# A change to a kernel

A Trainium2 kernel in raw Bass. Each change is traced through the code before it is run; then its result is given, and at the end why.

## The inputs

From the reference program:

~~~python
kernel_name = 'mk_seq_postln_d1_jaxref_r8_3d908b'
~~~

The reference program's inputs, by name, type and shape:

~~~text
L0_attn_x: float32 [4, 1024, 128]
L0_attn_ln_w: float32 [128]
L0_attn_ln_b: float32 [128]
L0_attn_W_in: float32 [128, 512]
L0_attn_conv_w: float32 [256, 1, 4]
L0_attn_conv_b: float32 [256]
L0_attn_W_xproj: float32 [256, 136]
L0_attn_W_dt: float32 [8, 256]
L0_attn_b_dt: float32 [256]
L0_attn_A_log: float32 [256, 64]
L0_attn_D: float32 [256]
L0_attn_W_out: float32 [256, 128]
L0_ffn_router_w: float32 [4, 128, 4]
L0_ffn_router_b: float32 [4, 4]
L0_ffn_ln_g: float32 [4, 4, 128]
L0_ffn_ln_b: float32 [4, 4, 128]
L0_ffn_w1: float32 [4, 4, 128, 512]
L0_ffn_b1: float32 [4, 4, 512]
L0_ffn_w2: float32 [4, 4, 512, 128]
L0_ffn_b2: float32 [4, 4, 128]
~~~

## The kernel

This version passes the check below. Parts that the changes do not touch are left out, as marked.

~~~python
from contextlib import ExitStack
import numpy as np
import concourse.bass as bass
from concourse import mybir
B, L, H = 4, 1024, 128
DI, N, R, KC = 256, 64, 8, 4
NL, E, F = 4, 4, 512
P = 128
HALVES = DI // P
BP = B // 2
TC = 128
NCH = BP * (L // TC)
DB = 128
NBLK = DI // DB
CB = 512 // TC
QD = 2 * CB
NQ = DB // QD
NP = DB // CB
PARTS = 3
RI = 16
ROWS = PARTS * 2 * RI
NRT = NP // RI
CPT = 4
SEG = TC + 1
TS = TC // 64
NT = NCH * TS
TT = 512
NIT = BP * (L // TT)
EPS = 1e-5
IBLK = 544
GT = 4
NG = NT // GT
SLOTS = NCH // BP + 1
def build(nc, x, vecs, chan, a_log, ident, sel, w_in, w_xproj, w_dt, w_out,
# ... lines 35 to 38 left out
    ALU = mybir.AluOpType
    ACT = mybir.ActivationFunctionType
    AX = mybir.AxisListType
    rows_d = nc.dram_tensor("rows_d", (NIT, 2, DI // 64, ROWS, CB, TT), bf16).ap()
    bc_d = nc.dram_tensor("bc_d", (NIT, 2, P, TT), fp32).ap()
    x1_d = nc.dram_tensor("x1_d", (NCH, P, TS, H), fp32).ap()
    u_d = nc.dram_tensor("u_d", (NIT, 2, DI, TT), fp32).ap()
    sz_d = nc.dram_tensor("sz_d", (NIT, 2, DI, TT), fp32).ap()
    ctx = ExitStack()
    with ctx:
        def sb(name, shape, dt=fp32):
            return ctx.enter_context(nc.sbuf_tensor(name, shape, dt))
        def sem(name):
            return ctx.enter_context(nc.semaphore(name))
        PS = ctx.enter_context(nc.psum_tensor("PS", [P, 8, 512], fp32))
# ... lines 54 to 68 left out
        ARENA = 36200
        arena = sb("arena", [P, ARENA])
        BEHIND = 11100
        with nc.sbuf_tensor("behind", [P, BEHIND], fp32) as behind:
# ... lines 73 to 75 left out
        at_, space, limit = [0], [arena], [ARENA]
        def shaped(v, shape):
            if len(shape) == 2:
                v = v.rearrange("p (a b) -> p a b", b=shape[1])
            elif len(shape) == 3:
                v = v.rearrange("p (a b c) -> p a b c", b=shape[1], c=shape[2])
            elif len(shape) == 4:
                v = v.rearrange("p (a b c d) -> p a b c d", b=shape[1], c=shape[2], d=shape[3])
            return v
        def carve(n):
            at_[0] += n
            assert at_[0] <= limit[0], at_[0]
            return space[0][:, at_[0] - n:at_[0]]
        def take(*shape):
            return shaped(carve(int(np.prod(shape))), shape)
        def take_bf16(*shape):
            return shaped(carve(int(np.prod(shape)) // 2).bitcast(bf16), shape)
        at_[0] = 0
        xt = take(2, 4, H)
        xn = take(2, 4, H)
# ... lines 96 to 100 left out
        dtr_s = take(2, TT)
        rest = take(2, 2, HALVES, TT)
        mag, one_p = rest[:, 0], rest[:, 1]
        slip = take(2, HALVES, TT)
        assert at_[0] >= DB * SEG
        part = [[take_bf16(2, HALVES, TT) for _ in range(PARTS)] for _ in range(2)]
        assert at_[0] <= 2 * DB * SEG
        lg = take(2, HALVES, TT)
        rl = take(2, HALVES, TT)
        dd = take(2, 2, HALVES, TT)
        bc_t = take(2, TT)
        win_s = take(4 * P)
# ... lines 113 to 116 left out
        rs_a = take(2, 4)
        at_[0] = 0
        hb = take(2, DB * SEG)
        usz = take(2, HALVES, 2, TC)
        xres = take(TS, H)
        G = take(HALVES, TS * P)
        ysb = take(TS, DI)
        xsum = take(TS, H)
        x1c = take(TS, H)
        st_m = take(TS, 6)
        mv_m = take(TS, 2)
        rs_m = take(TS)
        at_[0] = 0
        space[0], limit[0] = behind, BEHIND
        dA = take(2, QD * SEG)
        dB = take(2, QD * SEG)
        rows = take_bf16(2, 2 * NRT, 512)
        bc = take(2 * 2 * TC)
        sel_t = behind[:, at_[0]:at_[0] + RI * P]
        cd = take(TS * 4, IBLK)
        space[0], limit[0] = arena, ARENA
        at_[0] = 0
        w1_s = take(2, E, F)
        w1g = take(2, E, F)
        w1p = parts_w1[:].rearrange("p (l w e f) -> p l w e f", l=2, w=2, e=E)
        xhT = parts_xh[:].rearrange("p (g w t) -> p g w t", g=2, w=2)
        w2_s = take(2, E * GT, H)
        bias1 = take(2, E * GT)
        X = take(NT, H)
        X1 = take(NT, H)
        xTs = take(2, GT * P)
        xg = take(GT, P)
        xhs = take(GT, P)
        hT = take(2, GT, 512)
        lgt = take(GT, E)
        mx = take(GT)
        ex = take(GT, E)
        sm = take(GT)
        pr = take(GT, E)
        rank = take(GT, E)
        order = take(GT, E, E)
        selp = take(GT, E)
        comb = take(2, GT * E)
        csum = take(2, GT)
        combT = take(2, GT * P)
        st_f = take(GT, 6)
        mv_f = take(GT, 2)
        rs_f = take(GT)
        xo = take(2, GT, H)
        passed = sem("passed")
        a_var = sem("a_var")
        a_rs = sem("a_rs")
        p_var = sem("p_var")
        p_rs = sem("p_rs")
        f_var = sem("f_var")
        f_rs = sem("f_rs")
        o_var = sem("o_var")
        o_rs = sem("o_rs")
        weights = sem("weights")
        a_start = sem("a_start")
        zeroed = sem("zeroed")
        prepared = sem("prepared")
        a_x = [sem(f"a_x{i}") for i in range(2)]
        a_xn = sem("a_xn")
        a_tp = sem("a_tp")
# ... lines 182 to 197 left out
        a_ln = sem("a_ln")
        a_p1 = sem("a_p1")
        a_rest = sem("a_rest")
        a_p2 = sem("a_p2")
        a_p3 = sem("a_p3")
# ... lines 203 to 217 left out
        slot_ready = sem("slot_ready")
        carried = sem("carried")
        y_done = sem("y_done")
        evacuated = sem("evacuated")
        c_spread = sem("c_spread")
        bc_in = sem("bc_in")
        x1_out = sem("x1_out")
        x_in = sem("x_in")
        post_in = sem("post_in")
        post_t = sem("post_t")
# ... lines 228 to 230 left out
        p_link = sem("p_link")
        post_done = sem("post_done")
        f_g = sem("f_g")
        f_bp = sem("f_bp")
        f_bias = sem("f_bias")
        f_xT = sem("f_xT")
        f_xhT = sem("f_xhT")
        f_xTs = sem("f_xTs")
        f_xhTs = sem("f_xhTs")
        f_lg = sem("f_lg")
        f_link = sem("f_link")
        f_rt = sem("f_rt")
        f_cts = sem("f_cts")
        f_h = sem("f_h")
        f_gelu = sem("f_gelu")
        f_y = sem("f_y")
        f_yb = sem("f_yb")
        f_xg = sem("f_xg")
        f_xhu = sem("f_xhu")
        f_upper = sem("f_upper")
        f_wp = sem("f_wp")
        f_xn = sem("f_xn")
        f_lm = sem("f_lm")
        f_cw = sem("f_cw")
        f_ct = sem("f_ct")
        f_cs = sem("f_cs")
        f_x0 = sem("f_x0")
        f_sum = sem("f_sum")
        f_fin = sem("f_fin")
        f_fl = sem("f_fl")
        rows_in = [sem(f"rows_in{i}") for i in range(2)]
        f_w = [sem(f"f_w{i}") for i in range(2)]
        f_out = [sem(f"f_out{i}") for i in range(2)]
        CARRY0, Y0, EV0, POST0, FIN0, DU0, X0, LG0, XH0 = NBLK, 2, 2, 1, 1, 1, 16, 1, 1
        A_STORES = 2 * (2 + 1)
        ROW_STORES = 2 * PARTS * 2
        F_LOADS = 16 * (E + 2)
        FS0, FY0 = NG * E, 2 * NG * E
        P_LINKS = 3
        HIDDEN = (0, 1, 6)
        LEAD = 0
        P_SUM, SUM_PARTS, P_EVACUATE = 4, 24, 30
        P_TURN, Q_GATE, P_PROJECT, Q_STATS, P_STORE = 1, 2, 11, 6, 22
        block = ctx.enter_context(nc.Block())
        def run_layers(eng, begin, step):
            def layer(at_layer, following):
                step(at_layer, 0, 0, None, True)
                with eng.Fori(0, NG // 2 - 1) as g2:
                    for gp in range(2):
                        step(at_layer, g2 * 2 + gp + 1, 1 - gp, None, True)
                step(at_layer, NG - 1, 1, following, following is not None)
            begin((0, 0, 0))
            layer((0, 0, 0), (1, 0, 1))
            with eng.Fori(1, NL // 2) as l2:
                layer((l2 * 2 - 1, l2 - 1, 1), (l2 * 2, l2, 0))
                layer((l2 * 2, l2, 0), (l2 * 2 + 1, l2, 1))
            layer((NL - 1, NL // 2 - 1, 1), None)
        def apart(eng):
            eng.sem_inc(passed, 1)
        def tokens(v, m, s):
            pair, c = m // (NCH // BP), m % (NCH // BP)
            return v[bass.ds(pair * 2, 2), bass.ds(c * TC + s * 64, 64), :].rearrange("b t h -> t b h")
        def load_bc(eng, m):
            for b in range(2):
                eng.dma_start(bc[N * b:N * b + N, bass.ds(m % 2 * 2 * TC, 2 * TC)].rearrange("n (i t) -> n i t", t=TC),
                              bc_d[m // CPT, b, :, bass.ds(m % CPT * TC, TC)].rearrange("(i n) t -> n i t", n=N)
                              ).then_inc(bc_in, 16)
        def load_rows(eng, m, kk):
            for v in range(2):
                for g in range(NRT):
                    eng.dma_start(rows[0:ROWS, kk, v * NRT + g, :].rearrange("r (j t) -> r j t", t=TC),
                                  rows_d[m // CPT, v, kk * NRT + g, :, :, bass.ds(m % CPT * TC, TC)]
                                  ).then_inc(rows_in[kk], 16)
        def seg(v):
            return v.rearrange("p (c s) -> p c s", s=SEG)
        def run_blocks(eng, emit, tail):
            emit(0, 0, 0, 0)
            for kk in range(1, NBLK):
                emit(0, kk, 1, 0)
            with eng.Fori(1, NCH) as m:
                for kk in range(NBLK):
                    emit(m, kk, 1, int(kk == 1))
            tail(NCH - 1)
        @block.sync
        def _(sp):
            for dst, src in ((ident_s[:], ident), (sel_t[0:ROWS, :], sel), (vecs_s[:], vecs),
# ... lines 317 to 320 left out
                             (b1_s[:], b1)):
                sp.dma_start(dst, src).then_inc(weights, 16)
            def load_x(pair, half, bb):
                sp.dma_start(xt[:, bb], x[bass.ds(pair * 2 + bb, 1), half * TT:(half + 1) * TT, :]
                             .rearrange("b (s p) h -> p (b s) h", p=P)).then_inc(a_x[bb], 16)
            for bb in range(2):
                load_x(0, 0, bb)
            with sp.Fori(0, BP) as bp:
                for half in range(2):
# ... lines 330 to 345 left out
                    for bb in range(2):
                        sp.wait_ge(a_p3, 2 * it + bb + 3)
                        apart(sp)
                        for w in range(PARTS):
                            for gl in range(2):
                                r0 = w * 2 * RI + bb * RI
                                sp.dma_start(
                                    rows_d[it].rearrange("v (gh gl) r j t -> gl r j (v gh) t", gl=2)
                                    [gl, r0:r0 + RI].rearrange("i j q t -> (i j) q t"),
                                    part[bb][w][64 * gl:64 * gl + 64].rearrange("p v h t -> p (v h) t")
                                    ).then_inc(a_rows, 16)
            for bb in range(2):
# ... lines 358 to 362 left out
            def emit(m, kk, before, post):
                blk = m * NBLK + kk
                if before:
                    sp.wait_ge(du_ready, (blk - 1) * NP + DU0)
                    apart(sp)
                    if kk == 0:
                        sp.wait_ge(bc_in, 32 * m)
                        apart(sp)
                        load_bc(sp, m)
                    load_rows(sp, m, kk)
                if kk == 1:
                    sp.wait_ge(post_done, m + POST0)
                    apart(sp)
                    for i, dram in enumerate((u_d, sz_d)):
                        for h in range(HALVES):
                            sp.dma_start(usz[:, i, h, :, :], dram[m // CPT, :, h * P:(h + 1) * P,
                                                                  bass.ds(m % CPT * TC, TC)]
                                         .rearrange("b p t -> p b t")).then_inc(post_in, 16)
                    for s in range(TS):
                        sp.dma_start(xres[:, s, :], tokens(x, m, s)).then_inc(post_in, 16)
            run_blocks(sp, emit, lambda m: None)
            sp.wait_ge(carried, NCH * NBLK + CARRY0)
            sp.wait_ge(x1_out, 16 * NCH + X0)
            for dst in (X, X1):
                sp.dma_start(dst.rearrange("p (m s) h -> p m (s h)", s=TS),
                             x1_d.rearrange("m p s h -> p m (s h)")).then_inc(x_in, 16)
            sp.wait_ge(post_done, NCH + POST0)
            with sp.Fori(0, NL // 2) as l2:
                for lp in range(2):
                    l = l2 * 2 + lp
                    sp.wait_ge(f_y, NG * E * (l + 1))
                    sp.dma_start(w1_s[:, lp],
                                 w1[l].rearrange("e h f -> h e f")).then_inc(f_w[lp], 16)
                    for e in range(E):
                        sp.dma_start(w2_s[:, lp, e * GT:(e + 1) * GT], w2[l, e].rearrange("(c p) h -> p c h", p=P)
                                     ).then_inc(f_w[lp], 16)
                    sp.dma_start(b2_s[:, lp], b2[l]).then_inc(f_w[lp], 16)
            with sp.Fori(0, NG // 2) as g2:
                for gp in range(2):
                    g = g2 * 2 + gp
                    sp.wait_ge(f_fin, g + 1 + FIN0)
                    apart(sp)
                    for s in range(GT):
                        sp.dma_start(tokens(out, g * (GT // TS) + s // TS, s % TS), xo[:, gp, s, :]
                                     ).then_inc(f_out[gp], 16)
            sp.wait_ge(f_out[0], 8 * NT + 64)
            sp.wait_ge(f_out[1], 8 * NT + 64)
        @block.gpsimd
        def _(pool):
            nc.gpsimd.memset(xi[:, :, :, 0:KC - 1], 0.0).then_inc(a_pad, 1)
            nc.gpsimd.memset(carry[:], 0.0).then_inc(zeroed, 1)
            nc.gpsimd.memset(neg_half[:], -0.5).then_inc(zeroed, 1)
            nc.gpsimd.memset(euler[:], float(np.e)).then_inc(zeroed, 1)
            pool.wait_ge(zeroed, 3)
            def rsqrt(rs, asked, answered, count):
                pool.wait_ge(asked, count)
                nc.gpsimd.tensor_tensor(rs, rs, neg_half[:, 0:rs.shape[-1]], ALU.pow).then_inc(answered, 1)
                pool.wait_ge(answered, count)
                apart(pool)
            nc.gpsimd.memset(dA, 0.0).then_inc(prepared, 1)
            pool.wait_ge(prepared, 3)
            nc.gpsimd.memset(cd, 0.0).then_inc(zeroed, 1)
            pool.wait_ge(zeroed, 4)
            pool.sem_inc(a_stored, 16)
            pool.sem_inc(a_rows, 16)
            pool.sem_inc(a_p3, 2)
            pool.sem_inc(carried, CARRY0)
            pool.sem_inc(y_done, Y0)
            pool.sem_inc(evacuated, EV0)
            pool.sem_inc(post_done, POST0)
            pool.sem_inc(du_ready, DU0)
            pool.sem_inc(x1_out, X0)
            pool.sem_inc(post_t, 1)
            pool.sem_inc(f_lg, LG0)
            pool.sem_inc(f_xhT, XH0)
            pool.sem_inc(f_y, FY0)
            pool.sem_inc(f_gelu, 3)
            pool.sem_inc(f_fin, FIN0)
            pool.sem_inc(f_out[0], 64)
            pool.sem_inc(f_out[1], 64)
            with pool.Fori(0, BP) as bp:
                for half in range(2):
                    it = bp * 2 + half
                    for bb in range(2):
                        rsqrt(rs_a[:, bb], a_var, a_rs, 2 * it + bb + 1)
                    for bb in range(2):
                        pool.wait_ge(a_p1, 2 * it + bb + 1)
                        nc.gpsimd.tensor_tensor(rest[:, bb], dd[:, bb], part[bb][0], ALU.subtract).then_inc(a_rest, 1)
                    for bb in range(2):
                        pool.wait_ge(a_p2, 2 * it + bb + 1)
                        nc.gpsimd.tensor_tensor(part[bb][2], rest[:, bb], part[bb][1], ALU.subtract).then_inc(a_p3, 1)
            pool.wait_ge(a_p3, 2 * NIT + 2)
            pool.wait_ge(a_end, 4)
            def emit(m, kk, before, post):
                blk = m * NBLK + kk
                if kk == 1:
                    pool.wait_ge(y_done, blk - 1 + Y0)
                    pool.wait_ge(bc_in, 32 * (m + 1))
                    pool.wait_ge(carried, blk + CARRY0)
                    for b in range(2):
                        dst = cd[64 * b:64 * b + 64].rearrange("p g (i s) -> p g i s", s=34)[:, :, :, b]
                        src = bc[64 * b:64 * b + 64, bass.ds(m % 2 * 2 * TC + TC, TC)].rearrange(
                            "p (g i) -> p g i", i=16)
                        nc.gpsimd.tensor_copy(dst, src).then_inc(c_spread, 1)
                    pool.wait_ge(c_spread, 2 * m + 2)
                pool.wait_ge(carried, blk - NBLK + 1 + CARRY0)
                slot = m % (NCH // BP)
                for q in range(NQ):
                    if before or q > 1:
                        pool.wait_ge(scan_done, blk * NQ + q - 1)
                    nc.gpsimd.tensor_copy(seg(dB[:, q % 2])[:, :, 0],
                                          carry[:, slot, kk * DB + q * QD:kk * DB + (q + 1) * QD]
                                          ).then_inc(slot_ready, 1)
                    if post and q == Q_STATS + 2:
                        rsqrt(rs_m, p_var, p_rs, m)
                pool.wait_ge(scan_done, blk * NQ + NQ)
                nc.gpsimd.tensor_copy(carry[:, slot + 1, kk * DB:(kk + 1) * DB],
                                      seg(hb[:, kk])[:, :, TC]).then_inc(carried, 1)
            run_blocks(pool, emit, lambda m: rsqrt(rs_m, p_var, p_rs, m + 1))
            def stage_exp(n):
                pool.wait_ge(f_lg, n + 1 + LG0)
                nc.gpsimd.tensor_tensor(ex, euler[:].unsqueeze(2).broadcast_to([P, GT, E]), lgt, ALU.pow
                                        ).then_inc(f_rt, 1)
            def prepare(l, pair, lp):
                pool.wait_ge(f_w[lp], F_LOADS * (pair + 1))
                pool.wait_ge(f_y, NG * E * (l + 1))
                for e in range(E):
                    nc.gpsimd.tensor_tensor(w1g[:, lp, e], w1_s[:, lp, e],
                                            g_s[:, bass.ds(l * E + e, 1)].broadcast_to([P, F]), ALU.mult
                                            ).then_inc(f_g, 1)
            def begin(first_layer):
                prepare(*first_layer)
                rsqrt(rs_f, f_var, f_rs, 1)
                stage_exp(0)
            def step(layer, g, gp, new, more):
                n = layer[0] * NG + g
                if more:
                    rsqrt(rs_f, f_var, f_rs, n + 2)
                if new:
                    prepare(*new)
                if more:
                    stage_exp(n + 1)
            run_layers(pool, begin, step)
            with pool.Fori(0, NG) as g:
                rsqrt(rs_f, o_var, o_rs, g + 1)
        @block.scalar
        def _(act):
            act.wait_ge(weights, 16 * 14)
            nc.scalar.activation(A_s[:], A_s[:], ACT.Exp).then_inc(a_start, 1)
            with act.Fori(0, BP) as bp:
                for half in range(2):
                    it = bp * 2 + half
                    for bb in range(2):
                        act.wait_ge(a_tp, 2 * it + bb + 1)
                        nc.scalar.activation(xnT[:, bb], PS[:, 4 * bb + 3, :], ACT.Identity, bias=vecs_s[:, 1:2],
                                             scale=vecs_s[:, 0:1]).then_inc(a_xnT, 1)
                    for bb in range(2):
                        act.wait_ge(a_xip, 2 * it + bb + 1)
                        nc.scalar.activation(xi[:, bb, :, KC - 1:], PS[:, 4 * bb:4 * bb + 2, :], ACT.Identity
                                             ).then_inc(a_xi, 1)
# ... lines 523 to 549 left out
                    for bb in range(2):
                        act.wait_ge(a_du, 2 * it + bb + 1)
                        nc.scalar.activation(part[bb][0], dd[:, bb], ACT.Identity).then_inc(a_p1, 1)
                    for bb in range(2):
                        act.wait_ge(a_rest, 2 * it + bb + 1)
                        nc.scalar.activation(part[bb][1], rest[:, bb], ACT.Identity).then_inc(a_p2, 1)
            load_bc(act, 0)
            load_rows(act, 0, 0)
# ... lines 558 to 560 left out
            def evacuate(m, kk):
                act.wait_ge(y_done, m * NBLK + kk + 1 + Y0)
                if kk == 0:
                    act.wait_ge(post_t, m + 1)
                nc.scalar.activation(ysb[:, :, kk * DB:(kk + 1) * DB],
                                     PS[:, 4 + kk, 0:TS * DB].rearrange("p (s d) -> p s d", d=DB),
                                     ACT.Identity).then_inc(evacuated, 1)
            def store_x1(m):
                act.wait_ge(post_done, m + 1 + POST0)
                act.dma_start(x1_d[m], x1c).then_inc(x1_out, 16)
            def emit(m, kk, before, post):
                blk = m * NBLK + kk
# ... lines 573 to 588 left out
            def tail(m):
                evacuate(m, NBLK - 1)
                store_x1(m)
            run_blocks(act, emit, tail)
            def step(layer, g, gp, new, more):
                l, pair, lp = layer
                n = l * NG + g
                if isinstance(g, int) and g == 0:
                    act.wait_ge(f_bias, l + 1)
                for e in range(E):
                    act.wait_ge(f_y, FY0 + E * n + e - 1)
                    for c in range(GT):
                        act.wait_ge(f_h, E * GT * n + GT * e + c + 1)
                        nc.scalar.activation(hT[:, e % 2, c], PS[:, HIDDEN[(GT * e + c) % 3], :], ACT.Gelu,
                                             bias=bias1[:, lp, e * GT + c:e * GT + c + 1]
                                             ).then_inc(f_gelu, 1)
            run_layers(act, lambda first_layer: None, step)
        @block.tensor
        def _(pe):
# ... lines 608 to 645 left out
            pe.sem_inc(a_end, 1)
            def sum_states(m, kk, part):
                if part == 0:
                    blk = m * NBLK + kk
# ... lines 650 to 659 left out
                if part == SUM_PARTS - 1:
                    last.then_inc(y_done, 1)
            def turn(m):
                pe.wait_ge(evacuated, (m + 1) * NBLK + EV0)
                for h in range(HALVES):
                    for s in range(TS):
                        last = nc.tensor.transpose(PS[:, 6, (h * TS + s) * P:(h * TS + s + 1) * P],
                                                   ysb[:, s, h * P:(h + 1) * P], ident_s[:])
                last.then_inc(post_t, 1)
            def project(m):
                pe.wait_ge(g_done, m + 1)
                for s in range(TS):
                    for h in range(HALVES):
                        last = nc.tensor.matmul(PS[:, 7, s * P:(s + 1) * P], G[:, h, s * P:(s + 1) * P],
                                                wout_s[:, h], start=(h == 0), stop=(h == 1))
                last.then_inc(out_ready, 1)
            def spread_delta(blk, kk, p, reused):
                if reused:
                    pe.wait_ge(exp_done, blk * NP + p - 1)
                i, g = p % RI, p // RI
                nc.tensor.matmul(PS[:, p % 2, :], selb[:, i * P:(i + 1) * P], rows[0:ROWS, kk, g, :],
                                 start=True, stop=True).then_inc(arg_ready, 1)
            def spread_du(blk, kk, p, reused):
                if reused:
                    pe.wait_ge(mult_done, blk * NP + p - 1)
                i, g = p % RI, p // RI
                nc.tensor.matmul(PS[:, 2 + p % 2, :], selb[:, i * P:(i + 1) * P], rows[0:ROWS, kk, NRT + g, :],
                                 start=True, stop=True).then_inc(du_ready, 1)
# ... lines 688 to 702 left out
            def tail(m):
                for p in range(NP - LEAD, NP):
                    spread_du(m * NBLK + NBLK - 1, NBLK - 1, p, 1)
                for part in range(SUM_PARTS):
                    sum_states(m, NBLK - 1, part)
                turn(m)
                project(m)
            run_blocks(pe, emit, tail)
            def stage_xt(n):
                pe.wait_ge(f_xg, n + 1)
                pe.wait_ge(f_lg, n + LG0)
                for s in range(GT):
                    last = nc.tensor.transpose(PS[:, 4, s * P:(s + 1) * P], xg[:, s], ident_s[:])
                last.then_inc(f_xT, 1)
            def stage_xh(n):
                pe.wait_ge(f_xn, n + 1)
                for s in range(GT):
                    last = nc.tensor.transpose(PS[:, 5, s * P:(s + 1) * P], xhs[:, s], ident_s[:])
                last.then_inc(f_xhT, 1)
            def stage_route(n, l, gp):
                pe.wait_ge(f_xTs, n + 1)
                for s in range(GT):
                    last = nc.tensor.matmul(PS[:, 4, s * E:(s + 1) * E], xTs[:, gp, s * P:(s + 1) * P],
                                            rw_s[:, bass.ds(l * E, E)], start=True, stop=True)
                last.then_inc(f_lm, 1)
            def stage_ct(n, gp):
                pe.wait_ge(f_cw, n + 1)
                for s in range(GT):
                    last = nc.tensor.transpose(PS[0:E, 5, s * P:(s + 1) * P], comb[:, gp, s * E:(s + 1) * E],
                                               ident_s[:])
                last.then_inc(f_ct, 1)
            def stage_b2(n, lp, gp):
                pe.wait_ge(f_cts, n + 1)
                for s in range(GT):
                    last = nc.tensor.matmul(PS[:, 7, s * P:(s + 1) * P], combT[0:E, gp, s * P:(s + 1) * P],
                                            b2_s[0:E, lp], start=True, stop=True)
                last.then_inc(f_yb, 1)
            def bias_of_offset(l, pair, lp):
                pe.wait_ge(f_w[lp], F_LOADS * (pair + 1))
                for ec in range(E * GT):
                    e, c = ec // GT, ec % GT
                    last = nc.tensor.matmul(PS[:, 4, ec:ec + 1], w1_s[:, lp, e, c * P:(c + 1) * P],
                                            lb_s[:, bass.ds(l * E + e, 1)], start=True, stop=True)
                last.then_inc(f_bp, 1)
                pe.wait_ge(f_bias, l + 1)
            def first(n, lp, gp, e):
                for c in range(GT):
                    i = E * GT * n + GT * e + c
                    pe.wait_ge(f_gelu, i + (3 if e == c == 0 else 1))
                    for part_w, part_x in ((0, 0), (0, 1), (1, 0)):
                        last = nc.tensor.matmul(PS[:, HIDDEN[(GT * e + c) % 3], :],
                                                w1p[:, lp, part_w, e, c * P:(c + 1) * P],
                                                xhT[:, gp, part_x],
                                                start=(part_w + part_x == 0), stop=(part_w == 1))
                    last.then_inc(f_h, 1)
            def second(n, lp, e):
                pe.wait_ge(f_gelu, E * GT * n + GT * e + GT + 3)
                pe.wait_ge(f_sum, FS0 + E * n + e - 1)
                for s in range(GT):
                    for c in range(GT):
                        last = nc.tensor.matmul(PS[:, 2 + e % 2, s * P:(s + 1) * P], hT[:, e % 2, c, s * P:(s + 1) * P],
                                                w2_s[:, lp, e * GT + c], start=(c == 0), stop=(c == GT - 1))
                last.then_inc(f_y, 1)
            def begin(first_layer):
                pe.wait_ge(f_lg, LG0)
                bias_of_offset(*first_layer)
                stage_xt(0)
                stage_xh(0)
                stage_route(0, 0, 0)
                stage_ct(0, 0)
                stage_b2(0, 0, 0)
                pe.wait_ge(f_xhTs, 1)
            def step(layer, g, gp, new, more):
                l, pair, lp = layer
                n = l * NG + g
# ... lines 778 to 804 left out
        def _(dve):
            def moments(link, links, src, st, mv, rs, tiles, asked):
                for s in range(tiles):
                    last = nc.vector.bn_stats(st[:, s, :], src(s))
                last.then_inc(link, 1)
                dve.wait_ge(link, links + 1)
                apart(dve)
                for s in range(tiles):
                    last = nc.vector.bn_aggr(mv[:, s, :], st[:, s, :])
                last.then_inc(link, 1)
                dve.wait_ge(link, links + 2)
                nc.vector.tensor_scalar(rs, mv[:, :, 1], EPS, None, ALU.add).then_inc(asked, 1)
            def scaled(src, mv, rs, dst, tiles):
                for s in range(tiles):
                    last = nc.vector.tensor_scalar(dst(s), src(s), mv[:, s, 0:1], rs[:, s:s + 1],
                                                   ALU.subtract, ALU.mult)
                return last
            def normalise(link, links, src, st, mv, rs, dst, tiles, asked, answered, count):
                moments(link, links, src, st, mv, rs, tiles, asked)
                dve.wait_ge(answered, count)
                return scaled(src, mv, rs, dst, tiles)
# ... lines 826 to 830 left out
            with dve.Fori(0, BP) as bp:
                for half in range(2):
# ... lines 833 to 837 left out
                    for bb in range(2):
                        dve.wait_ge(a_rs, 2 * it + bb + 1)
                        scaled(lambda s: xt[:, bb, s], mv_a[:, bb], rs_a[:, bb], lambda s: xn[:, bb, s], 4
                               ).then_inc(a_xn, 1)
                    for bb in range(2):
                        dve.wait_ge(a_xi, 2 * it + bb + 1)
                        for t in range(KC):
                            for h in range(HALVES):
# ... lines 846 to 849 left out
                                else:
                                    last = nc.vector.scalar_tensor_tensor(conv[:, bb, h], xi[:, bb, h, t:t + TT], tap,
                                                                          conv[:, bb, h], ALU.mult, ALU.add)
                            if t < KC - 1:
                                last.then_inc(a_tap, 1)
# ... lines 855 to 866 left out
                    for bb in range(2):
                        dve.wait_ge(a_mag, 4 * it + 1 + bb)
                        for h in range(HALVES):
                            last = nc.vector.tensor_scalar(rl[:, bb, h], PS[:, 4 * bb + 2 + h, :],
                                                           chan_s[:, h, KC + 1:KC + 2], 0.0, ALU.add, ALU.max)
                        last.then_inc(a_rl, 1)
                    for bb in range(2):
                        dve.wait_ge(a_mag, 4 * it + 3 + bb)
                        nc.vector.tensor_scalar(one_p[:, bb], mag[:, bb], 1.0, None, ALU.add).then_inc(a_onep, 1)
                    for bb in range(2):
                        dve.wait_ge(a_onep, 2 * it + bb + 1)
                        nc.vector.scalar_tensor_tensor(slip[:, bb], one_p[:, bb], 1.0, mag[:, bb], ALU.subtract,
                                                       ALU.subtract).then_inc(a_slip, 1)
                    for bb in range(2):
                        dve.wait_ge(a_ln, 2 * it + bb + 1)
                        dve.wait_ge(a_slip, 2 * it + bb + 1)
                        nc.vector.tensor_tensor(lg[:, bb], lg[:, bb], slip[:, bb], ALU.subtract).then_inc(a_exact, 1)
                    for bb in range(2):
                        dve.wait_ge(a_exact, 2 * it + bb + 1)
                        dve.wait_ge(a_rl, 2 * it + bb + 1)
                        nc.vector.tensor_tensor(dd[:, bb, 0], lg[:, bb], rl[:, bb], ALU.add).then_inc(a_delta, 1)
                    for bb in range(2):
                        dve.wait_ge(a_delta, 2 * it + bb + 1)
                        nc.vector.tensor_tensor(dd[:, bb, 1], dd[:, bb, 0], u_s[:, bb], ALU.mult).then_inc(a_du, 1)
            dve.wait_ge(a_du, 2 * NIT)
            dve.sem_inc(a_end, 1)
            dve.wait_ge(a_p3, 2 * NIT + 2)
            dve.wait_ge(a_end, 4)
            def gate(m):
                dve.wait_ge(post_in, 96 * m + 96)
                dve.wait_ge(post_t, m + 2)
                tok = lambda v: v.rearrange("p b (s t) -> p s t b", s=TS)
                flat = lambda v: v.rearrange("p (s t b) -> p s t b", s=TS, b=2)
                for h in range(HALVES):
                    last = nc.vector.scalar_tensor_tensor(flat(G[:, h]), tok(usz[:, 0, h]),
                                                          chan_s[:, h, KC + 2:KC + 3],
                                                          flat(PS[:, 6, h * TS * P:(h + 1) * TS * P]),
                                                          ALU.mult, ALU.add)
                last.then_inc(g_link, 1)
                dve.wait_ge(g_link, m + 1)
# ... lines 907 to 909 left out
            def chunk_stats(m):
                dve.wait_ge(out_ready, m + 1)
                nc.vector.scalar_tensor_tensor(xsum, xres, 2.0,
                                               PS[:, 7, 0:TS * H].rearrange("p (s h) -> p s h", h=H),
                                               ALU.mult, ALU.add).then_inc(p_link, 1)
                dve.wait_ge(p_link, m * P_LINKS + 1)
                moments(p_link, m * P_LINKS + 1, lambda s: xsum[:, s], st_m, mv_m, rs_m, TS, p_var)
            def chunk_norm(m):
                dve.wait_ge(x1_out, 16 * m + X0)
                dve.wait_ge(p_rs, m + 1)
                scaled(lambda s: xsum[:, s], mv_m, rs_m, lambda s: x1c[:, s], TS).then_inc(post_done, 1)
            def emit(m, kk, before, post):
                blk = m * NBLK + kk
                dve.wait_ge(bc_in, 32 * (m + 1))
                Bc = bc[:, bass.ds(m % 2 * 2 * TC, TC)].unsqueeze(1).broadcast_to([P, CB, TC])
                def times_b(q, r):
                    if before or q > 1:
                        dve.wait_ge(scan_done, blk * NQ + q - 1)
                    dve.wait_ge(du_ready, blk * NP + 2 * q + r + 1 + DU0)
                    nc.vector.tensor_tensor(seg(dB[:, q % 2])[:, r * CB:(r + 1) * CB, 1:],
                                            PS[:, 2 + r, :].rearrange("p (c t) -> p c t", c=CB), Bc,
                                            ALU.mult).then_inc(mult_done, 1)
                times_b(0, 0)
                for q in range(NQ):
# ... lines 934 to 938 left out
                    dve.wait_ge(slot_ready, blk * NQ + q + 1)
                    if q == 0 and kk == 1 and isinstance(m, int):
                        dve.wait_ge(a_rows, NIT * 16 * ROW_STORES + 16)
                    if q == 0:
                        dve.wait_ge(y_done, blk - 1 + Y0)
                        dve.wait_ge(carried, blk - 1 + CARRY0)
                    nc.vector.tensor_tensor_scan(hb[:, kk, q * QD * SEG:(q + 1) * QD * SEG], dA[:, q % 2],
                                                 dB[:, q % 2], 0.0, ALU.mult, ALU.add).then_inc(scan_done, 1)
                    if post and q == Q_GATE:
                        gate(m - 1)
                    if post and q == Q_STATS:
                        chunk_stats(m - 1)
                    if post and q == Q_STATS + 1:
                        chunk_norm(m - 1)
            def tail(m):
                gate(m)
                chunk_stats(m)
                chunk_norm(m)
            run_blocks(dve, emit, tail)
            dve.wait_ge(carried, NCH * NBLK + CARRY0)
            dve.wait_ge(post_done, NCH + POST0)
            dve.wait_ge(f_w[0], F_LOADS)
            nc.vector.memset(order, 0.0).then_inc(f_sum, FS0)
            dve.wait_ge(f_sum, FS0)
            dve.wait_ge(x_in, 32)
            F_LINKS = 12
            def at(v, g, s):
                return v[:, bass.ds(g * GT + s, 1), :].rearrange("p a h -> p (a h)")
            def stage_norm(n, g):
                dve.wait_ge(f_sum, E * n + E)
                dve.wait_ge(f_xhT, n + XH0)
                nc.vector.tensor_copy(xg, X[:, bass.ds(g * GT, GT), :]).then_inc(f_xg, 1)
                normalise(f_link, n * F_LINKS, lambda s: at(X, g, s), st_f, mv_f, rs_f, lambda s: xhs[:, s], GT,
                          f_var, f_rs, n + 1).then_inc(f_xn, 1)
            def stage_xt(n, gp):
                dve.wait_ge(f_xT, n + 1)
                nc.vector.tensor_copy(xTs[:, gp], PS[:, 4, :]).then_inc(f_xTs, 1)
            def each(v):
                return v.unsqueeze(2).broadcast_to([P, GT, E])
            def stage_scores(n, l):
                dve.wait_ge(f_lm, n + 1)
                nc.vector.tensor_tensor(lgt, PS[:, 4, 0:GT * E].rearrange("p (s e) -> p s e", e=E),
                                        rb_s[:, bass.ds(l * E, E)].unsqueeze(1).broadcast_to([P, GT, E]),
                                        ALU.add).then_inc(f_link, 1)
                dve.wait_ge(f_link, n * F_LINKS + 3)
                nc.vector.reduce_max(mx, lgt, AX.X).then_inc(f_link, 1)
                dve.wait_ge(f_link, n * F_LINKS + 4)
                nc.vector.tensor_tensor(lgt, lgt, each(mx), ALU.subtract).then_inc(f_lg, 1)
            def stage_router(n, gp):
                dve.wait_ge(f_rt, n + 1)
# ... lines 989 to 1016 left out
            def stage_cts(n, gp):
                dve.wait_ge(f_ct, n + 1)
                nc.vector.tensor_copy(combT[0:E, gp], PS[0:E, 5, :]).then_inc(f_cts, 1)
            def start_sum(n, g, gp):
                dve.wait_ge(f_yb, n + 1)
                dve.wait_ge(f_cs, n + 1)
                for s in range(GT):
                    last = nc.vector.scalar_tensor_tensor(at(X, g, s), at(X, g, s), csum[:, gp, s:s + 1],
                                                          PS[:, 7, s * P:(s + 1) * P], ALU.mult, ALU.add)
                last.then_inc(f_x0, 1)
            def add_expert(n, g, gp, e):
                dve.wait_ge(f_y, FY0 + E * n + e + 1)
                dve.wait_ge(f_x0, n + 1)
                dve.wait_ge(f_sum, FS0 + E * n + e)
                for s in range(GT):
                    last = nc.vector.scalar_tensor_tensor(at(X, g, s), PS[:, 2 + e % 2, s * P:(s + 1) * P],
                                                          comb[:, gp, s * E + e:s * E + e + 1], at(X, g, s),
                                                          ALU.mult, ALU.add)
                last.then_inc(f_sum, 1)
            def split_xh(n, gp):
                dve.wait_ge(f_xhT, n + 1 + XH0)
                nc.vector.tensor_copy(xhT[:, gp, 0], PS[:, 5, :]).then_inc(f_xhu, 1)
                dve.wait_ge(f_xhu, n + 1)
                nc.vector.tensor_tensor(xhT[:, gp, 1], PS[:, 5, :], xhT[:, gp, 0].bitcast(fp32), ALU.subtract).then_inc(f_xhTs, 1)
            def split_w1(l, lp):
                for e in range(E):
                    dve.wait_ge(f_g, E * l + e + 1)
                    nc.vector.tensor_copy(w1p[:, lp, 0, e], w1g[:, lp, e]).then_inc(f_upper, 1)
                for e in range(E):
                    dve.wait_ge(f_upper, E * l + e + 1)
                    nc.vector.tensor_tensor(w1p[:, lp, 1, e], w1g[:, lp, e], w1p[:, lp, 0, e].bitcast(fp32), ALU.subtract
                                            ).then_inc(f_wp, 1)
            def add_bias(l, lp):
                dve.wait_ge(f_bp, l + 1)
                nc.vector.tensor_tensor(bias1[:, lp], PS[:, 4, 0:E * GT], b1_s[:, bass.ds(l * E * GT, E * GT)],
                                        ALU.add).then_inc(f_bias, 1)
            def begin(first_layer):
                add_bias(0, 0)
                stage_norm(0, 0)
                stage_xt(0, 0)
                split_xh(0, 0)
                stage_scores(0, 0)
                stage_router(0, 0)
                stage_cts(0, 0)
                split_w1(0, 0)
            def step(layer, g, gp, new, more):
                l, pair, lp = layer
                n = l * NG + g
                next_l, _, next_lp = new or layer
                if new:
                    add_bias(next_l, next_lp)
                if more:
                    stage_norm(n + 1, 0 if new else g + 1)
                start_sum(n, g, gp)
                if more:
                    stage_xt(n + 1, 1 - gp)
                add_expert(n, g, gp, 0)
                if more:
                    split_xh(n + 1, 1 - gp)
                    stage_scores(n + 1, next_l)
                add_expert(n, g, gp, 1)
                if more:
                    stage_router(n + 1, 1 - gp)
                add_expert(n, g, gp, 2)
                if more:
                    stage_cts(n + 1, 1 - gp)
                if new:
                    split_w1(next_l, next_lp)
                add_expert(n, g, gp, 3)
            run_layers(dve, begin, step)
            O_LINKS = 3
            with dve.Fori(0, NG // 2) as g2:
                for gp in range(2):
                    g = g2 * 2 + gp
                    dve.wait_ge(f_sum, FS0 + NG * NL * E)
                    dve.wait_ge(f_fin, g + FIN0)
                    tiles = lambda v: v[:, bass.ds(g * GT, GT), :]
                    nc.vector.tensor_tensor(xhs, tiles(X), tiles(X1), ALU.add).then_inc(f_fl, 1)
                    dve.wait_ge(f_fl, g * O_LINKS + 1)
                    dve.wait_ge(f_out[gp], 64 * g2 + 64)
                    normalise(f_fl, g * O_LINKS + 1, lambda s: xhs[:, s], st_f, mv_f, rs_f, lambda s: xo[:, gp, s], GT,
                              o_var, o_rs, g + 1).then_inc(f_fin, 1)
_INS = ["x", "vecs", "chan", "a_log", "ident", "sel", "w_in", "w_xproj", "w_dt", "w_out",
        "router_w", "router_b", "ln_g", "ln_b", "w1", "b1", "w2", "b2"]
def kernel(L0_attn_x, L0_attn_ln_w, L0_attn_ln_b, L0_attn_W_in, L0_attn_conv_w, L0_attn_conv_b, L0_attn_W_xproj,
           L0_attn_W_dt, L0_attn_b_dt, L0_attn_A_log, L0_attn_D, L0_attn_W_out, L0_ffn_router_w, L0_ffn_router_b,
           L0_ffn_ln_g, L0_ffn_ln_b, L0_ffn_w1, L0_ffn_b1, L0_ffn_w2, L0_ffn_b2):
    import concourse.bacc as bacc
    from concourse.bass_utils import run_bass_kernel_spmd
    f = lambda v: np.asarray(v)
    halves = lambda v: f(v).reshape(HALVES, P).T[:, :, None]
    sel = np.zeros((PARTS, 2, RI, RI, 2, N), np.float32)
    for b in range(2):
        for i in range(RI):
            sel[:, b, i, i, b, :] = 1.0
    data = {
        "x": f(L0_attn_x),
        "vecs": np.stack([f(L0_attn_ln_w), f(L0_attn_ln_b)], 1),
        "chan": np.concatenate([f(L0_attn_conv_w).reshape(HALVES, P, KC).transpose(1, 0, 2), halves(L0_attn_conv_b),
                                halves(L0_attn_b_dt), halves(L0_attn_D)], 2),
        "a_log": np.concatenate([f(L0_attn_A_log).T] * 2, 0),
        "ident": np.eye(P, dtype=np.float32),
        "sel": sel.reshape(ROWS, RI * P),
        "w_in": f(L0_attn_W_in), "w_xproj": f(L0_attn_W_xproj), "w_dt": f(L0_attn_W_dt), "w_out": f(L0_attn_W_out),
        "router_w": f(L0_ffn_router_w).transpose(1, 0, 2).reshape(H, NL * E),
        "router_b": np.concatenate([f(L0_ffn_router_b).reshape(1, NL * E)] * P, 0),
        "ln_g": f(L0_ffn_ln_g).reshape(NL * E, H).T,
        "ln_b": f(L0_ffn_ln_b).reshape(NL * E, H).T,
        "w1": f(L0_ffn_w1),
        "b1": f(L0_ffn_b1).reshape(NL * E * GT, P).T,
        "w2": f(L0_ffn_w2),
        "b2": f(L0_ffn_b2),
    }
    nc = bacc.Bacc("TRN2", target_bir_lowering=False, num_devices=1)
    arrays, args = {}, []
    for name in _INS:
        a = np.ascontiguousarray(data[name])
        arrays[f"in_{name}"] = a
        args.append(nc.dram_tensor(f"in_{name}", a.shape, mybir.dt.from_np(a.dtype), kind="ExternalInput").ap())
    out = nc.dram_tensor("out_dram", (B, L, H), mybir.dt.float32, kind="ExternalOutput").ap()
    build(nc, *args, out)
    r = run_bass_kernel_spmd(nc, [arrays], core_ids=[0])
    return r.results[0]["out_dram"]
~~~

## The check

Each version is built for the chip and then run in the instruction-level simulator with its race detector on. The run must end, and the outputs must be finite and agree with the reference within bounds. A version can fail by a data race, a semaphore race, a deadlock, NaN or inf, wrong values, a read of memory that it has not written, or a refusal by the build. The simulator fills memory that was never written with NaN and refuses most reads of bytes that still belong to an earlier tile.

## Change 1, to the kernel above

~~~diff
--- before.py
+++ after.py
@@ -143,6 +143,7 @@
         w2_s = take(2, E * GT, H)
         bias1 = take(2, E * GT)
         X = take(NT, H)
+        assert at_[0] <= DB * SEG
         X1 = take(NT, H)
         xTs = take(2, GT * P)
         xg = take(GT, P)
@@ -163,6 +164,11 @@
         mv_f = take(GT, 2)
         rs_f = take(GT)
         xo = take(2, GT, H)
+        xsum_o = take(GT, H)
+        st_o = take(GT, 6)
+        mv_o = take(GT, 2)
+        rs_o = take(GT)
+        assert at_[0] <= 2 * DB * SEG
         passed = sem("passed")
         a_var = sem("a_var")
         a_rs = sem("a_rs")
@@ -246,6 +252,7 @@
         f_y = sem("f_y")
         f_yb = sem("f_yb")
         f_xg = sem("f_xg")
+        f_last = sem("f_last")
         f_xhu = sem("f_xhu")
         f_upper = sem("f_upper")
         f_wp = sem("f_wp")
@@ -381,12 +388,12 @@
                     for s in range(TS):
                         sp.dma_start(xres[:, s, :], tokens(x, m, s)).then_inc(post_in, 16)
             run_blocks(sp, emit, lambda m: None)
-            sp.wait_ge(carried, NCH * NBLK + CARRY0)
-            sp.wait_ge(x1_out, 16 * NCH + X0)
-            for dst in (X, X1):
-                sp.dma_start(dst.rearrange("p (m s) h -> p m (s h)", s=TS),
-                             x1_d.rearrange("m p s h -> p m (s h)")).then_inc(x_in, 16)
-            sp.wait_ge(post_done, NCH + POST0)
+            sp.wait_ge(y_done, NCH * NBLK - 1 + Y0)
+            sp.wait_ge(carried, NCH * NBLK - 1 + CARRY0)
+            sp.wait_ge(x1_out, 16 * (NCH - 1) + X0)
+            chunks = lambda v, lo, hi: v.rearrange("p (m s) h -> p m (s h)", s=TS)[:, lo:hi]
+            stored = lambda lo, hi: x1_d[lo:hi].rearrange("m p s h -> p m (s h)")
+            sp.dma_start(chunks(X, 0, NCH - 1), stored(0, NCH - 1)).then_inc(x_in, 16)
             with sp.Fori(0, NL // 2) as l2:
                 for lp in range(2):
                     l = l2 * 2 + lp
@@ -397,6 +404,8 @@
                         sp.dma_start(w2_s[:, lp, e * GT:(e + 1) * GT], w2[l, e].rearrange("(c p) h -> p c h", p=P)
                                      ).then_inc(f_w[lp], 16)
                     sp.dma_start(b2_s[:, lp], b2[l]).then_inc(f_w[lp], 16)
+            sp.wait_ge(x1_out, 16 * NCH + X0)
+            sp.dma_start(chunks(X1, 0, NCH), stored(0, NCH)).then_inc(x_in, 16)
             with sp.Fori(0, NG // 2) as g2:
                 for gp in range(2):
                     g = g2 * 2 + gp
@@ -445,9 +454,6 @@
                     it = bp * 2 + half
                     for bb in range(2):
                         rsqrt(rs_a[:, bb], a_var, a_rs, 2 * it + bb + 1)
-                    for bb in range(2):
-                        pool.wait_ge(a_p1, 2 * it + bb + 1)
-                        nc.gpsimd.tensor_tensor(rest[:, bb], dd[:, bb], part[bb][0], ALU.subtract).then_inc(a_rest, 1)
                     for bb in range(2):
                         pool.wait_ge(a_p2, 2 * it + bb + 1)
                         nc.gpsimd.tensor_tensor(part[bb][2], rest[:, bb], part[bb][1], ALU.subtract).then_inc(a_p3, 1)
@@ -502,9 +508,10 @@
                     prepare(*new)
                 if more:
                     stage_exp(n + 1)
+                if isinstance(layer[0], int) and layer[0] == NL - 1 and not (isinstance(g, int) and g == 0):
+                    rsqrt(rs_o, o_var, o_rs, g)
             run_layers(pool, begin, step)
-            with pool.Fori(0, NG) as g:
-                rsqrt(rs_f, o_var, o_rs, g + 1)
+            rsqrt(rs_o, o_var, o_rs, NG)
         @block.scalar
         def _(act):
             act.wait_ge(weights, 16 * 14)
@@ -888,6 +895,9 @@
                     for bb in range(2):
                         dve.wait_ge(a_delta, 2 * it + bb + 1)
                         nc.vector.tensor_tensor(dd[:, bb, 1], dd[:, bb, 0], u_s[:, bb], ALU.mult).then_inc(a_du, 1)
+                    for bb in range(2):
+                        dve.wait_ge(a_p1, 2 * it + bb + 1)
+                        nc.vector.tensor_tensor(rest[:, bb], dd[:, bb], part[bb][0], ALU.subtract).then_inc(a_rest, 1)
             dve.wait_ge(a_du, 2 * NIT)
             dve.sem_inc(a_end, 1)
             dve.wait_ge(a_p3, 2 * NIT + 2)
@@ -960,7 +970,9 @@
             dve.wait_ge(f_w[0], F_LOADS)
             nc.vector.memset(order, 0.0).then_inc(f_sum, FS0)
             dve.wait_ge(f_sum, FS0)
-            dve.wait_ge(x_in, 32)
+            dve.wait_ge(x_in, 16)
+            nc.vector.tensor_copy(X[:, NT - TS:], x1c).then_inc(f_last, 1)
+            dve.wait_ge(f_last, 1)
             F_LINKS = 12
             def at(v, g, s):
                 return v[:, bass.ds(g * GT + s, 1), :].rearrange("p a h -> p (a h)")
@@ -1050,6 +1062,19 @@
                 dve.wait_ge(f_bp, l + 1)
                 nc.vector.tensor_tensor(bias1[:, lp], PS[:, 4, 0:E * GT], b1_s[:, bass.ds(l * E * GT, E * GT)],
                                         ALU.add).then_inc(f_bias, 1)
+            O_LINKS = 3
+            def finish(g, gp):
+                dve.wait_ge(x_in, 32)
+                dve.wait_ge(f_sum, FS0 + E * (NG * (NL - 1) + g + 1))
+                dve.wait_ge(f_fin, g + FIN0)
+                tiles = lambda v: v[:, bass.ds(g * GT, GT), :]
+                nc.vector.tensor_tensor(xsum_o, tiles(X), tiles(X1), ALU.add).then_inc(f_fl, 1)
+                dve.wait_ge(f_fl, g * O_LINKS + 1)
+                dve.wait_ge(f_out[gp], 64 * (g // 2) + 64)
+                normalise(f_fl, g * O_LINKS + 1, lambda s: xsum_o[:, s], st_o, mv_o, rs_o, lambda s: xo[:, gp, s],
+                          GT, o_var, o_rs, g + 1).then_inc(f_fin, 1)
+            def last_layer(l):
+                return isinstance(l, int) and l == NL - 1
             def begin(first_layer):
                 add_bias(0, 0)
                 stage_norm(0, 0)
@@ -1082,20 +1107,11 @@
                     stage_cts(n + 1, 1 - gp)
                 if new:
                     split_w1(next_l, next_lp)
+                if last_layer(l) and not (isinstance(g, int) and g == 0):
+                    finish(g - 1, 1 - gp)
                 add_expert(n, g, gp, 3)
             run_layers(dve, begin, step)
-            O_LINKS = 3
-            with dve.Fori(0, NG // 2) as g2:
-                for gp in range(2):
-                    g = g2 * 2 + gp
-                    dve.wait_ge(f_sum, FS0 + NG * NL * E)
-                    dve.wait_ge(f_fin, g + FIN0)
-                    tiles = lambda v: v[:, bass.ds(g * GT, GT), :]
-                    nc.vector.tensor_tensor(xhs, tiles(X), tiles(X1), ALU.add).then_inc(f_fl, 1)
-                    dve.wait_ge(f_fl, g * O_LINKS + 1)
-                    dve.wait_ge(f_out[gp], 64 * g2 + 64)
-                    normalise(f_fl, g * O_LINKS + 1, lambda s: xhs[:, s], st_f, mv_f, rs_f, lambda s: xo[:, gp, s], GT,
-                              o_var, o_rs, g + 1).then_inc(f_fin, 1)
+            finish(NG - 1, 1)
 _INS = ["x", "vecs", "chan", "a_log", "ident", "sel", "w_in", "w_xproj", "w_dt", "w_out",
         "router_w", "router_b", "ln_g", "ln_b", "w1", "b1", "w2", "b2"]
 def kernel(L0_attn_x, L0_attn_ln_w, L0_attn_ln_b, L0_attn_W_in, L0_attn_conv_w, L0_attn_conv_b, L0_attn_W_xproj,
~~~

### Trace

1. Hunks in order.
- Two asserts on `at_[0]`; new arena buffers `xsum_o`, `st_o`, `mv_o`, `rs_o`.
- New semaphore `f_last`.
- SP: the waits on `y_done`, `carried`, `x1_out` stop one block or chunk earlier; `X` gets chunks 0..14 only; the wait on `post_done` is removed.
- SP: the `X1` load moves behind the weight loop, after `x1_out` is full.
- Pool: the `rest` subtraction (`a_p1`, `a_rest`) is removed.
- Pool: `rsqrt(rs_o, ...)` moves into the last layer's `step`, plus one at the end.
- DVE: the `rest` subtraction is added after the `a_du` loop.
- DVE: `x_in` 16, copy of `x1c` into `X[:, NT - TS:]`, wait on `f_last`.
- DVE: `finish` replaces the final loop and is called inside the last layer.

2. Constants: NCH 16, NBLK 2, NT 32, TS 2, NG 8, `DB * SEG` = 128·129 = 16512. Arena offsets in fp32 elements, expert phase: `w1_s` 0–4096, `w1g` to 8192, `w2_s` to 12288, `bias1` to 12320, `X` 12320–16416. First assert: 16416 ≤ 16512, in bytes 65664 against 66048, holds. Then `X1` to 20512, `xTs` 21536, `xg` 22048, `xhs` 22560, `hT` 26656, small tiles (16+4+16+4+16+16+64+16+32+8 = 192) 26848, `combT` 27872, statistics (36) 27908, `xo` 28932, `xsum_o` 29444, the new statistics (36) 29480. Second assert: 29480 ≤ 33024 holds. Scan phase: `hb[:, 0]` 0–16512, `hb[:, 1]` 16512–33024, and `usz`, `xres`, `G`, `ysb`, `xsum`, `x1c` start at 33024. So no expert buffer overlaps the post-chunk buffers.

3. Can the early `X` load and the weight loads overwrite `hb[:, 0]` while it is in use? The last kk=0 block is blk 30. `carried` ≥ 31+2 = 33 means 31 carry copies, blocks 0..30, so Pool's read of `seg(hb[:, 0])` is complete; that copy waited on `scan_done` for all scans of block 30. `y_done` ≥ 33 means 31 `sum_states` finishes, also through block 30, the same count that `evacuate(15, 0)` uses (30+1+2). Block 31 writes `hb[:, 1]` only. The matmuls of `sum_states` and parts of the `emit` of ACT, PE and DVE are left out; the printed DVE guard `dve.wait_ge(y_done, blk - 1 + Y0)` treats `y_done` of block blk−2 as freeing that half, which matches. `w1_s` and `w2_s` lie below 12288, inside the freed half.

4. The DRAM side: `x1_out` ≥ 16·15+16 = 256 means stores of chunks 0..14 landed, which is what `stored(0, NCH - 1)` reads. Can a second store in flight fill the count? The Trainium skill, "DMA: Bandwidth & Descriptors", warns that two DMAs on one semaphore can do so. Store m+1 waits on `post_done`, raised by `chunk_norm(m+1)`, which first does `dve.wait_ge(x1_out, 16 * m + X0)` for its own m, so the previous store has landed. One store at a time is in flight. The store of chunk 15 writes `x1_d[15]`, disjoint from the read.

5. The removed `sp.wait_ge(post_done, NCH + POST0)` guarded the weight loads. Their SBUF targets in the arena are below 12288 (step 3). `b2_s` is a separate name whose allocation is left out. Pool's `prepare(0)` writes `w1g` after `f_w[0]`, which follows SP's waits; its last carry copy reads `hb[:, 1]`. PE's `begin` follows its own `tail` and uses bank 4 as before; `stage_xt` waits on `f_xg` from DVE.

6. `x_in` now has two writers at different times. The `X` load brings it to 16, and DVE waits for 16. Can the `X1` load overlap it? It is issued after the weight loop; layer l=2 there waits `f_y` ≥ 96 with FY0 = 64, so 32 `second` calls have run, each behind DVE's `f_sum`, behind `dve.wait_ge(x_in, 16)`. The values 16 and 32 are each reached by one DMA. `X1` occupies 16416–20512, across the tail of `hb[:, 0]` and into `hb[:, 1]`. By then DVE has passed `carried` ≥ 34, and `post_done` ≥ 17 follows PE's last `sum_states`, `turn`, `project`. That order reaches SP through `f_y`.

7. Does SP block `finish`? l=3 waits `f_y` ≥ 128, the end of layer 1; then `x1_out` ≥ 272, long met; the load completes during layer 2. `finish` first runs in layer 3, so `x_in` ≥ 32 is reachable.

8. The copy into `X[:, 30:]`: shape [P, 2, 128], equal to `x1c`. `x1c` was written by `chunk_norm(15)`, and `dve.wait_ge(post_done, NCH + POST0)` precedes the read. The destination 16160–16416 is in `hb[:, 0]`, disjoint from chunks 0..14; DVE observed `x_in` 16, which follows SP's waits of step 3. ACT's `store_x1(15)` only reads `x1c`. `f_last` ≥ 1 orders the copy before `stage_norm`.

9. The moved `rest` subtraction. DVE raises `a_du` for both bb, ACT writes `part[bb][0]` and raises `a_p1`, DVE waits 2·it+bb+1, raises `a_rest`, ACT continues, Pool waits `a_p2`. No cycle. fp32 minus bf16 in SBUF from partition 0 is legal on DVE. `rest[:, bb]` aliases `mag`/`one_p`, whose DVE readers (`slip`) finished before the `a_slip` waits, and ACT's Ln before `a_ln`. `dd` reads are ordered through `a_du` → `a_p1`. Can trip it+1 overwrite `rest` while Pool of trip it still reads it? Formerly Pool itself wrote `rest`, behind its wait on `a_p1`. Now DVE at trip it+1 passes `a_rs` ≥ 2(it+1)+bb+1, raised by Pool's `rsqrt`. For bb=0 of trip it+1 that instruction follows both subtractions on Pool, so DVE's wait for its increment covers them. The write also follows `a_p1` of trip it+1, from ACT writing `part[bb][0]`, and `mag` in the same bytes is written earlier in that trip, so whatever guards `mag` against Pool's read guards this write through `a_mag`. Those guard lines are left out; the change does not touch them.

10. `finish` counts. Last layer: `step` runs g=0 (int, skipped), g=1..6 in the loop, g=7. `finish(g-1, 1-gp)`: g=1 has gp=1, slot 0; g=2 has gp=0, slot 1; g=7 has gp=1, `finish(6, 0)`; the final call is `finish(7, 1)`. Slots match SP's `xo[:, gp]`. `f_sum` for g=0: 32+4·25 = 132, all four experts of n=24; for g=7: 32+128 = 160, the total. `f_fin` ≥ g+1 frees `xsum_o`, `mv_o`, `rs_o`. `f_out[gp]` ≥ 64·(g//2)+64: g=0 64 preset, g=2 128 after group 0's four stores, g=7 256. `//` on a loop value is already in `m // CPT`. `f_fl` counts three per call. All new buffers are written before being read.

11. Deadlock between Pool and DVE? Pool's step(g): `rsqrt(rs_f)` n+2, `stage_exp(n+1)`, `rsqrt(rs_o)` count g. DVE's step(g): `stage_norm`, `stage_scores`, `stage_router`, then `finish(g-1)`, raising `o_var` to g and waiting `o_rs` ≥ g. Same order on both sides. g=7 has `more` false on both; Pool then serves counts 7 and 8. `finish` precedes `add_expert(n, g, gp, 3)`, only delaying PE, and needs nothing from PE of that step. In layer 3 `stage_norm` and `add_expert` touch groups g, g+1, never g−1.

12. Weighing: no printed line yields a fault; counts, slots and asserts agree. The riskiest access is the early `X` load over `hb[:, 0]`, closed by `sp.wait_ge(y_done, NCH * NBLK - 1 + Y0)` with the `carried` wait. The residual risk is a race in the left-out lines. The forecast is a pass.

Verdict before the run: it passes the check (chance of passing: 80 in 100).

### Result

The version passed the check.

## Why change 1 passed

A near version failed with a data race:

~~~text
RaceCondition: Single-core race (core 0)
READ(x1_d) without proper synchronization with prior op WRITE(x1_d) that updates x1_out to 272, but this READ only waited on x1_out >= 256. Both are SDMA packets (numbered per (queue, engine) ring, over the whole run, in the order their producers registered them): prior is packets on HWDGE queue of Activation (qActDynamicHW) engines 0,1,2,3,4,5,6,7,8,9,10,11,12,13,14,15 (#21 on engine 0); current is packets on HWDGE queue of SP (qSPDynamicHW) engines 0,1,2,3,4,5,6,7,8,9,10,11,12,13,14,15 (#371 on engine 0): different DMA queues, and nothing but a waited semaphore orders packets across queues.  [cut]
[cut]
~~~

From that version to this one (the hunks that bear on the fault; 5 others are left out):

~~~diff
--- before.py
+++ after.py
@@ -405,4 +405,5 @@
                                      ).then_inc(f_w[lp], 16)
                     sp.dma_start(b2_s[:, lp], b2[l]).then_inc(f_w[lp], 16)
+            sp.wait_ge(x1_out, 16 * NCH + X0)
             sp.dma_start(chunks(X1, 0, NCH), stored(0, NCH)).then_inc(x_in, 16)
             with sp.Fori(0, NG // 2) as g2:
~~~

The exposed place is the round trip through `x1_d`. ACT's `store_x1` writes `x1_d[m]` and adds 16 to `x1_out`, which starts at X0 = 16. The change lowers SP's early wait to `16 * (NCH - 1) + X0` = 256, which covers the stores of chunks 0..14. That is enough for `stored(0, NCH - 1)` into `X`; the last chunk of `X` comes from `x1c` in SBUF.

The `X1` load reads `stored(0, NCH)`, chunk 15 included. That store takes `x1_out` to 272, and no other printed wait reaches 272: `chunk_norm(15)` waits for 256. The line that keeps it right is `sp.wait_ge(x1_out, 16 * NCH + X0)` directly before the `X1` load. The original kernel had the same wait ahead of both loads.

The near version lacked this line. Its message names the pair: a READ of `x1_d` on SP's queue that waited for 256, against the WRITE on Activation's queue that raises `x1_out` to 272.

The rule stands in the message and in the Trainium skill, "DMA: Bandwidth & Descriptors": a DMA that reads what an earlier DMA wrote must be issued after a wait on that DMA's full completion count. The `f_y` waits in between say nothing of that store's completion. The chip was not run.

The trace in hindsight. Steps 4 and 7 held the deciding counts, 256 and 272, but step 7 passed the wait off as "long met", a guess about timing; nothing else orders that read. Step 12 ranked the `X` load riskiest and omitted it.

Step 6, "each behind DVE's `f_sum`, behind `dve.wait_ge(x_in, 16)`", is false: `second` for n=0, e=0 and 1 waits for 31 and 32, met by the memset before that wait; e=2 needs 33. The conclusion stands: PE's `begin` waits on `f_xg`, which DVE raises after that wait.

Step 1 lists SP's wait on `y_done` among those that stop earlier; that wait is new, and only the `carried` and `x1_out` waits were lowered.

Step 9, "`mag` in the same bytes", is false for bb=1: `rest[:, 1]` is `one_p`.

Steps 3, 5 and 9 rested on left-out lines; the pass settles them for the simulator only.

To carry over. When a wait on a store's completion semaphore is lowered so that a partial load can start early, list every later load of the same DRAM tensor and check that each waits for the count of the last store it reads.
